# A change to a kernel

A Trainium2 kernel in raw Bass. Each change is traced through the code before it is run; then its result is given, and at the end why.

## The inputs

The reference program's inputs, by name, type and shape:

~~~text
x: float32 [4, 512, 256]
ctx_1024: float32 [4, 512, 256]
mask_Bx1x1xS2_if0: int32 [4, 1, 1, 512]
g_xattn: float32 [1]
g_ffn: float32 [1]
L0_xattn_wq: float32 [256, 256]
L0_xattn_bq: float32 [256]
L0_xattn_wk: float32 [256, 256]
L0_xattn_bk: float32 [256]
L0_xattn_wv: float32 [256, 256]
L0_xattn_bv: float32 [256]
L0_xattn_gqw: float32 [512, 1]
L0_xattn_gkw: float32 [512, 1]
L0_xattn_wo: float32 [256, 256]
L0_xattn_bo: float32 [256]
L0_ffn_Wq: float32 [256, 256]
L0_ffn_bq: float32 [256]
L0_ffn_Wk: float32 [256, 256]
L0_ffn_bk: float32 [256]
L0_ffn_Wv: float32 [256, 256]
L0_ffn_bv: float32 [256]
L0_ffn_Wo: float32 [256, 256]
L0_ffn_bo: float32 [256]
L0_ffn_router_w: float32 [256, 1]
L0_ffn_router_b: float32 [1]
L0_ffn_W1: float32 [4, 256, 1024]
L0_ffn_b1: float32 [4, 1024]
L0_ffn_W2: float32 [4, 1024, 256]
L0_ffn_b2: float32 [4, 256]
L0_ffn_ln1_g: float32 [256]
L0_ffn_ln1_b: float32 [256]
L0_ffn_ln2_g: float32 [256]
L0_ffn_ln2_b: float32 [256]
~~~

## The kernel

This version passes the check below. Parts that the changes do not touch are left out, as marked.

~~~python
import numpy as np
import concourse.bass as bass
from concourse import mybir
from contextlib import ExitStack
fp32 = mybir.dt.float32
fp32r = mybir.dt.float32r
int32 = mybir.dt.int32
uint32 = mybir.dt.uint32
ALU = mybir.AluOpType
ACT = mybir.ActivationFunctionType
AX = mybir.AxisListType
def gated_block_kernel(nc, x, ctx, g_xattn, g_ffn, wq, bq, wk, bk, wv, bv, gqw, gkw, wo, bo,
                       Wq, Bq, Wk, Bk, Wv, Bv, Wo, Bo, router_w, router_b, W1, b1, W2, b2,
                       ln1_g, ln1_b, ln2_g, ln2_b, out):
    B, S, D = x.shape
    H = 16
    DH = D // H
    E, _, F = W1.shape
    P = 128
    TT = S // P
    KD = D // P
    NT = B * TT
    NTOK = B * S
    NF = F // P
    EPS = 1e-5
    SCALE = DH ** -0.5
    G = 4
# ... lines 28 to 34 stand in the diff
    m_dram = nc.dram_tensor("m_dram", (2, 32, 4, 32), fp32, kind="Internal").ap()
    res_dram = nc.dram_tensor("res_dram", (NTOK, D), fp32, kind="Internal").ap()
    tok_dram = nc.dram_tensor("tok_dram", (NTOK, 2 * D), fp32, kind="Internal").ap()
    xf_dram, x1_dram = tok_dram[:, 0:D], tok_dram[:, D:2 * D]
    es = ExitStack()
    with es:
        def sb(name, shape, dt=fp32):
            return es.enter_context(nc.sbuf_tensor(name, shape, dt))
# ... lines 43 to 48 left out
        rows_bc = sb("rows_bc", [P, 9, D])
        BO, BO2, BV, G1, B1, RW, G2, B2, GRW = range(9)
        b1_col = sb("b1_col", [P, E * NF])
# ... lines 52 to 55 left out
        gsum = sb("gsum", [P, 4])
        bG = sb("bG", [P, 2 * KD])
        gqw_col, cols = columns[:, 0:TT], columns[:, TT:TT + 5 * KD].rearrange("p (i k) -> p i k", k=KD)
        ident = sb("ident", [P, P])
# ... lines 60 to 80 left out
        dots, means, rstds = sb("dots", [P, NT]), sb("means", [P, NT]), sb("rstds", [P, NT])
        keys = sb("keys", [P, NT])
        b2_bc = sb("b2_bc", [P, E, D])
        with ExitStack() as attention:
# ... lines 85 to 96 left out
            QS = att("QS", [P, H // 2, S], fp32r)
            KS = att("KS", [P, H // 2, S], fp32r)
# ... lines 99 to 104 left out
        xin, cin = xc[:, 0:TT, :], xc[:, TT:2 * TT, :]
        xT, cT = xcT[:, 0:KD, :], xcT[:, KD:2 * KD, :]
        oT = oC[:, 0:KD, :]
        W2_sb = [xc, xcT[:, :, :].rearrange("p k (h d) -> p (k h) d", d=D), oC[:, :, :].rearrange("p k (h d) -> p (k h) d", d=D), w_first]
        hid = t_a[:, :, :].rearrange("p t d -> p (t d)").rearrange("p (r f n) -> p r f n", r=2, f=2)
        W1_lo = sb("W1_lo", [P, E * KD, F], fp32r)
# ... lines 111 to 120 stand in the diff
        not_first = sb("not_first", [P, E, NT])
        least = sb("least", [P, E])
        thresholds = sb("thresholds", [P, NTOK // SLOT])
        lo_is, hi_is = sb("lo_is", [P, P]), sb("hi_is", [P, COLS])
        token_id = sb("token_id", [P, NT])
        slot_x = sb("slot_x", [P, SA, 2 * D])
# ... lines 127 to 133 stand in the diff
        ids, load_ids = sb("ids", [P, SA + COLS], int32), sb("load_ids", [P, COLS], int32)
        ids_now, load_next_ids = sb("ids_now", [P, SA], int32), sb("load_next_ids", [P, SA], int32)
        r_int, r_int2 = sb("r_int", [P, NT], int32), sb("r_int2", [P, NT], int32)
        r_f = sb("r_f", [P, NT])
        onehot, upto, place = sb("onehot", [P, E, NT]), sb("upto", [P, E, NT]), sb("place", [P, E, NT])
        n_over = sb("n_over", [P, E, NTOK // SLOT])
        n_slots, ends, base = sb("n_slots", [P, E]), sb("ends", [P, E]), sb("base", [P, E])
        ends_i = sb("ends_i", [P, E], int32)
# ... lines 142 to 144 left out
        amax = [psum(f"amax{i}", [P, 512]) for i in range(3)]
        sc, side = [[psum(f"{n}{i}", [P, 512]) for i in range(2)] for n in ("sc", "side")]
        pv = psum("pv", [P, 512])
        BANKS = side + sc + amax + [pv]
        OUT_BANKS = sc + side
        SEMS = {}
        def sems(names):
            return [SEMS.setdefault(n, sem(n)) for n in names.split()]
# ... lines 153 to 155 left out
        pool_ready, stack_ready, v1_ready, consts_ready, gates_ready = sems("pool_ready stack_ready v1_ready consts_ready gates_ready")
# ... lines 157 to 162 left out
        xT_done, cT_done, sT_done, hi_done, lo_done, v_done, max_done, mneg_done, mT_done = sems(
            "xT_done cT_done sT_done hi_done lo_done v_done max_done mneg_done mT_done")
        m_stored, x1_stored, res_stored, xf_stored, r_loaded = sems("m_stored x1_stored res_stored xf_stored r_loaded")
        m_loaded, qk_stored, stack_loaded = sems("m_loaded0 m_loaded1"), sems("qk_stored0 qk_stored1 qk_stored2 qk_stored3"), sems("stack0 stack1 stack2 stack3")
        sc_full, exp_done, pv_done, av_done, rec_done, an_done, aT_done = sems("sc_full exp_done pv_done av_done rec_done an_done aT_done")
        r_done, dot_done, xn_done, xfm_done, xf_done, keys_ready = sems("r_done dot_done xn_done xfm_done xf_done keys_ready")
        w2_loaded, route_step, onehot_done, counts_full, ends_ready, tok_id = sems(
            "w2_loaded route_step onehot_done counts_full ends_ready tok_id")
        x1_kept, x1_held, slot_ids, slot_free, xb_ready, slot_out, out_stored, slot_T, slot_xh, slot_xT_done = sems(
# ... lines 172 to 186 stand in the diff
            return (sc + side)[u % 4] if u >= WIDE else sc[u % 2]
        def maximum_of(m):
            return m // 16, m // 8 % 2, m // 2 % 4, 1 - m % 2
        def rows_of(c, n):
            return slice(64 * c, 64 * c + n)
        UNITS = 16 * G
# ... lines 193 to 216 left out
        EARLY = [(w, part) for w in (0, 1, 3) for part in range(2)]
        SPLITS = {202 + 4 * i: i for i in range(2 * 3)}
        SECOND_LAYERS = {144 + 10 * i: i for i in range(2 * E)}
        END = B * UNITS
# ... lines 221 to 229 left out
        def at(table, u):
# ... lines 231 to 359 left out
        def pool_program(pool):
# ... lines 361 to 401 left out
            def residual(b):
                pool.wait_ge(sT_full, b * 2 + 2)
                for t in range(TT):
                    nc.gpsimd.tensor_tensor(t_a[:, t, :], t_a[:, t, :], rows_bc[:, BO2, :], ALU.add).then_inc(res_done, 1)
                pool.wait_ge(res_done, b * TT + TT)
                pool.dma_start(token_rows(res_dram, b), t_a[:, :, :]).then_inc(res_stored, 16)
# ... lines 408 to 442 left out
            def split_early(w, part):
                n = (KD, NF)[w % 2] // 2
                whole, high, low = [t[:, part * n:(part + 1) * n, :] for t in expert_weights(w)]
                if (w, part) == EARLY[0][:2]:
                    pool.wait_ge(w_early, EARLY_LOADS * 16)
                    pool.wait_ge(pv_done, (B - 1) * 16)
                    for j in range(4):
                        pool.wait_ge(qk_stored[j], B * 16)
                nc.gpsimd.tensor_copy(high, whole).then_inc(early_split, 1)
# ... lines 452 to 468 stand in the diff
                pool.wait_ge(rec_done, b * G + g + 1)
                wait(pool, aT_done, b * 2 + g // 2)
                nc.gpsimd.tensor_tensor(an[:, :, g % 2, :], av_v[:, :, 0:DH], rec[:, :].unsqueeze(2).broadcast_to([P, S // 32, DH]), ALU.mult).then_inc(an_done, 1)
            for u in range(END + OVER):
                for b, what in at(GPSIMD, u):
                    if what[0] == "an":
# ... lines 475 to 482 left out
                        store_x1(b)
                    elif what == "residual":
                        residual(b)
                    elif what == "ln2":
                        ffn_scale(b)
                    elif what == "xf":
# ... lines 489 to 502 stand in the diff
            for v, first in ((gqw.rearrange("s o -> (s o)"), 0), (bq, 4), (bk, 6), (bv, 8), (Bq, 10), (Bk, 12)):
                n = v.shape[0] // P
                act.dma_start(column_rows[first:first + n, :], v.rearrange("(k p) -> k p", p=P)).then_inc(columns_loaded, 16)
            act.dma_start(w_sb["wv"][:, :, :], wv.rearrange("(k p) n -> p k n", p=P)).then_inc(wv_loaded, 16)
            act.wait_ge(columns_full, 1)
            nc.scalar.activation(columns[:, :], amax[2][:, 0:14], ACT.Identity).then_inc(columns_done, 1)
            def side_work(task, i, b):
                bank = BANKS[bank_of(task, i, b)]
# ... lines 511 to 556 left out
        def dve_program(dve):
# ... lines 558 to 726 left out
            for task, i in (("gv", 0), ("V", 0), ("Q", 0), ("V", 1), ("Q", 1)):
                side_work(task, i, 1)
            for m in range(16, AHEAD):
                row_maximum(m)
            side_work("Y", 0, 1)
# ... lines 732 to 745 stand in the diff
            tail_dve(dve)
        def pe_program(pe):
            last_use = [None] * len(BANKS)
            def transposes(bank, src, c, full, ready=None, b=0):
                for t in range(TT):
                    if ready is not None and c == 0:
                        pe.wait_ge(ready, t + 1 + b * TT)
                    last = nc.tensor.transpose(bank[:, t * P:(t + 1) * P], src[:, t, c * P:(c + 1) * P], ident[:, :])
                last.then_inc(full, 1)
            def features_out(bank, w, c, src, k, full):
                last = nc.tensor.matmul(bank[:, :], w[:, k, c * P:(c + 1) * P], src[:, k, :], start=(k == 0), stop=(k == KD - 1))
                if k == KD - 1:
                    last.then_inc(full, 1)
            def tokens_out(bank, w, j, src, tt, full):
                t = 2 * j + tt
                for k in range(KD):
                    last = nc.tensor.matmul(bank[:, tt * D:(tt + 1) * D], src[:, k, t * P:(t + 1) * P], w[:, k, :], start=(k == 0), stop=(k == KD - 1))
                if tt == 1:
                    last.then_inc(full, 1)
            def side_work(task, i, half, b):
                bank = BANKS[bank_of(task, i, b)]
# ... lines 767 to 776 left out
                elif task == "gv":
                    pe.wait_ge(xT_done, b * 2 + 2)
                    pe.wait_ge(csum_done, b * 2 + 2)
                    for a, (w, s) in enumerate((("wq", xsum), ("wk", csum))):
                        for c in range(KD):
                            for k in range(KD):
                                last = nc.tensor.matmul(bank[:, a * KD + c:a * KD + c + 1], w_sb[w][:, k, c * P:(c + 1) * P], s[:, k:k + 1], start=(k == 0), stop=(k == KD - 1))
# ... lines 784 to 821 left out
            def weighted_values(r):
# ... lines 823 to 828 left out
                for hh in range(HG):
                    pair, c = pair_of(g % G, hh)
                    last = nc.tensor.matmul(pv[32 * hh:32 * hh + 32, :], V1[b % 2][:, kc, 8 * c + pair, :],
# ... lines 832 to 873 left out
            for u in range(END + OVER):
                if u % 2 == 0:
                    for c in range(2):
                        if u + c < END:
                            score(u + c)
                        if u + c + AHEAD < END:
                            score_for_maxima(u + c + AHEAD)
                r = u - (PV_AFTER_WIDE if u >= WIDE else PV_AFTER)
                if r % 4 == 0 and 0 <= r < END:
                    weighted_values(r // 4)
                for b, (task, i, half) in at(BLOCKS, u):
# ... lines 885 to 890 stand in the diff
            for k in range(KD):
                pe.wait_ge(aT_done, (B - 1) * 2 + k + 1)
                for t in range(TT):
                    last = nc.tensor.matmul(OUT_BANKS[t][:, 0:D], aT[:, k, t * P:(t + 1) * P], w_sb["Wo"][:, k, :], start=(k == 0), stop=(k == KD - 1))
                    if k == KD - 1:
                        last.then_inc(last_O, 1)
                    if k == KD - 1 and t >= 1 and t + 1 < TT:
                        plus_residual(t + 1)
                if k == 0:
# ... lines 900 to 908 stand in the diff
                return [W1_sb[:, e * KD:(e + 1) * KD, :], W1_hi[e][:, :, :], W1_lo[:, e * KD:(e + 1) * KD, :]]
            return [W2_sb[e][:, :, :], W2_hi[e][:, :, :], W2_lo[:, e * NF:(e + 1) * NF, :]]
# ... lines 911 to 917 stand in the diff
        def split_weights(eng, ops, done, which):
            for w in which:
# ... lines 920 to 937 stand in the diff
                nc.gpsimd.tensor_tensor(rstd[0][:, 0:SA], var_eps[:, 0:SA], mhalf[:, 0:SA], ALU.pow).then_inc(slot_rstd, 1)
            def send(n):
                for a in range(SA):
                    pool.wait_ge(slot_out, n * SA + a + 2)
                    pool.sem_inc(pool_passed, 1)
                    nc.gpsimd.indirect_dma_start(out_rows, bass.IndirectOffsetOnAxis(ap=ids_now[:, a:a + 1], axis=0), slot_z[:, a, :], None,
                                                 bounds_check=NTOK - 1, oob_is_err=False).then_inc(out_stored, 16)
# ... lines 945 to 947 left out
            def next_out(n):
                sent(n)
                nc.gpsimd.tensor_copy(ids_now[:, :], ids[:, bass.ds(n * SA, SA)]).then_inc(slot_ids, 1)
                pool.wait_ge(slot_ids, n * 2 + 2)
                pool.sem_inc(pool_passed, 1)
            def keep_x1(n):
                nc.gpsimd.tensor_copy(slot_x1[:, :, :], next_x1[:, :, :]).then_inc(x1_kept, 1)
            def hold_x1(n):
# ... lines 956 to 963 stand in the diff
                        pool.sem_inc(pool_passed, 1)
                    hold_x1(i)
                    nc.gpsimd.tensor_copy(load_next_ids[:, :], load_ids[:, bass.ds(i * SA + SA, SA)]).then_inc(slot_ids, 1)
                    pool.wait_ge(slot_ids, i * 2 + 1)
                    pool.sem_inc(pool_passed, 1)
                    pool.wait_ge(x1_held, i + 1)
                    pool.sem_inc(pool_passed, 1)
# ... lines 971 to 977 left out
                    send(i)
            keep_x1(end)
            pool.sem_inc(slot_ids, 1)
            finish(end)
            next_out(end)
# ... lines 983 to 1014 stand in the diff
            dve.wait_ge(bn_done, B * 3 * TT)
            step = [0]
            def link(ins):
                step[0] += 1
                ins.then_inc(route_step, 1)
                dve.wait_ge(route_step, step[0])
            link(nc.vector.scalar_tensor_tensor(keys[:, :], means[:, :], gsum[:, 2:3], dots[:, :], ALU.mult, ALU.subtract))
# ... lines 1022 to 1026 left out
            dve.wait_ge(pool_ready, POOL_CONSTS + 2)
            link(nc.vector.tensor_tensor(r_f[:, :], r_int[:, :], keys[:, :], ALU.is_gt))
            link(nc.vector.tensor_tensor(r_int2[:, :], r_int[:, :], r_f[:, :], ALU.subtract))
            link(nc.vector.tensor_scalar(r_int[:, :], r_int2[:, :], E - 1, None, ALU.bitwise_and))
            nc.vector.tensor_tensor(onehot[:, :, :], r_int[:, :].unsqueeze(1).broadcast_to([P, E, NT]), expert_id[:, :].unsqueeze(2).broadcast_to([P, E, NT]), ALU.is_equal).then_inc(onehot_done, 1)
            for t in range(TT):
                nc.vector.scalar_tensor_tensor(t_r[:, t, :], OUT_BANKS[t][:, 0:D], mv[2][:, t, 0:1], rows_bc[:, G1, :], ALU.subtract, ALU.mult).then_inc(xg1_done, 1)
# ... lines 1034 to 1039 stand in the diff
            link(nc.vector.tensor_tensor_scan(ends[:, :], ones[:, 0:E], n_slots[:, :], 0.0, ALU.mult, ALU.add))
            nc.vector.tensor_copy(ends_i[:, :], ends[:, :]).then_inc(ends_ready, 1)
            nc.vector.tensor_tensor(place[:, :, :], upto[:, :, :], pv[:, 0:E * NT].rearrange("p (e t) -> p e t", e=E), ALU.add).then_inc(route_step, 1)
            step[0] += 1
            link(nc.vector.tensor_tensor(base[:, :], ends[:, :], n_slots[:, :], ALU.subtract))
            link(nc.vector.scalar_tensor_tensor(place[:, :, :], base[:, :].unsqueeze(2).broadcast_to([P, E, NT]), float(SLOT), place[:, :, :], ALU.mult, ALU.add))
            link(nc.vector.tensor_tensor(place[:, :, :], place[:, :, :], onehot[:, :, :], ALU.mult))
# ... lines 1047 to 1051 left out
            def low_hot(t):
                nc.vector.tensor_tensor(lo_hot[:, t:t + 4, :], lo_is[:, :].unsqueeze(1).broadcast_to([P, 4, P]), lo_i[:, t:t + 4].unsqueeze(2).broadcast_to([P, 4, P]), ALU.is_equal).then_inc(hot_done, 1)
            low_hot(0)
            dve.wait_ge(hot_done, 1)
            nc.vector.tensor_tensor(hi_hot[:, 1, :, :], hi_hot[:, 0, :, :].bitcast(fp32), token_id[:, :].unsqueeze(2).broadcast_to([P, NT, COLS]), ALU.mult).then_inc(hot_done, 1)
            for t in range(1, TT):
                low_hot(4 * t)
# ... lines 1059 to 1071 stand in the diff
                nc.vector.tensor_tensor(low, hid[:, q % 2, :, :], high.bitcast(fp32), ALU.subtract).then_inc(hid_split, 1)
            def residual(n):
                dve.wait_ge(xb_ready, n + 1)
                dve.wait_ge(slot_out, n * SA + 1)
                dve.wait_ge(y_full, n + 1)
                nc.vector.tensor_tensor(slot_y[:, 0, :], amax[0][:, 0:D], slot_xb[:, 0, :], ALU.add).then_inc(z_step, 1)
# ... lines 1078 to 1087 stand in the diff
                    nc.vector.bn_stats(stats[:, a, :], slot_y[:, a, :]).then_inc(z_step, 1)
                dve.wait_ge(z_step, n * 8 + 4)
                dve.sem_inc(dve_passed, 1)
                for a in range(SA):
                    nc.vector.bn_aggr(mv[0][:, a, :], stats[:, a, :]).then_inc(slot_mv, 1)
                dve.wait_ge(slot_mv, n * SA + SA)
                nc.vector.tensor_scalar(var_eps[:, 0:SA], mv[0][:, 0:SA, 1], EPS, None, ALU.add).then_inc(slot_ve, 1)
            def layernorm(n):
                dve.wait_ge(slot_rstd, n + 1)
                for a in range(SA):
                    nc.vector.tensor_scalar(slot_y[:, a, :], slot_y[:, a, :], mv[0][:, a, 0:1], rstd[0][:, a:a + 1], ALU.subtract, ALU.mult).then_inc(z_step, 1)
                for a in range(SA):
                    dve.wait_ge(z_step, n * 8 + 5 + a)
                    nc.vector.tensor_tensor(slot_y[:, a, :], slot_y[:, a, :], rows_bc[:, G2, :], ALU.mult).then_inc(z_step, 1)
                    if a == 0:
                        dve.wait_ge(x1_kept, n + 1)
# ... lines 1104 to 1165 stand in the diff
                for k, (xp, wp) in steps:
                    w = (W1_hi[e][:, k, f * P:(f + 1) * P], W1_lo[:, e * KD + k, f * P:(f + 1) * P])[wp]
                    last = nc.tensor.matmul(hid_bank[f % 4], w, slot_xT[:, xp, k, :], start=((k, (xp, wp)) == steps[0]), stop=((k, (xp, wp)) == steps[-1]))
                last.then_inc(hid_full, 1)
            def down(e, i, f):
                pe.wait_ge(hid_split, i * (NF // 2) + f // 2 + 3)
                if f == 0:
                    pe.wait_ge(y_free, i + 1)
                for a in range(SA):
                    for xp, wp in PARTS:
                        w = (W2_hi[e][:, f, :], W2_lo[:, e * NF + f, :])[wp]
# ... lines 1177 to 1194 stand in the diff
            for a in range(SA):
                pe.wait_ge(slot_xa[a], end * 16 + 16)
        block = es.enter_context(nc.Block())
        @block.sync
        def _(sp):
            sp_program(sp)
        @block.gpsimd
        def _(pool):
            pool_program(pool)
        @block.scalar
        def _(act):
            act_program(act)
        @block.vector
        def _(dve):
            dve_program(dve)
        @block.tensor
        def _(pe):
# ... lines 1212 to 1231 left out
~~~

## The check

Each version is built for the chip and then run in the instruction-level simulator with its race detector on. The run must end, and the outputs must be finite and agree with the reference within bounds. A version can fail by a data race, a semaphore race, a deadlock, NaN or inf, wrong values, a read of memory that it has not written, or a refusal by the build. The simulator fills memory that was never written with NaN and refuses most reads of bytes that still belong to an earlier tile.

## Change 1, to the kernel above

~~~diff
--- before.py
+++ after.py
@@ -28,7 +28,9 @@
     HG = H // G
     SLOT = 256
     SA = SLOT // P
-    MAXS = NTOK // SLOT + E
+    MAXS = NTOK // SLOT + E + 1
+    FIRST = (B - 1) * TT
+    FIRST_BASE = -2 * NTOK
     COLS = (MAXS + 1) * SA
     PAD = 2 * NTOK
     qk_dram = nc.dram_tensor("qk_dram", (4, 2, P, S), fp32, kind="Internal").ap()
@@ -111,10 +113,11 @@
         W2_lo = sb("W2_lo", [P, E * NF, D], fp32r)
         W1_hi = [sb(f"W1_hi{e}", [P, KD, F], fp32r) for e in range(1, E)]
         hid_hi, hid_lo = sb("hid_hi", [P, NF, SLOT], fp32r), sb("hid_lo", [P, NF, SLOT], fp32r)
-        lo_hot = hid_hi[:, :, :].rearrange("p f n -> p (f n)").rearrange("p (t n) -> p t n", n=P)
+        first_lo_hot = hid_lo[:, 0:FIRST * P // SLOT, :].rearrange("p f n -> p (f n)").rearrange("p (t n) -> p t n", n=P)
         W1_hi.insert(0, sb("W1_hi0", [P, KD, F], fp32r))
         slot_xT = sb("slot_xT", [P, 2, KD, SLOT], fp32r)
         W2_hi = [sb(f"W2_hi{e}", [P, NF, D], fp32r) for e in range(E)]
+        lo_hot = W2_hi[E - 1][:, :, :].rearrange("p f n -> p (f n)").rearrange("p (t n) -> p t n", n=P)
         before = sb("before", [P, P])
         ones = sb("ones", [P, P])
         expert_id = sb("expert_id", [P, E])
@@ -127,7 +130,14 @@
         slot_z = sb("slot_z", [P, SA, D])
         slot_xb = sb("slot_xb", [P, SA, D])
         slot_y = sb("slot_y", [P, SA, D])
-        no_rows = sb("no_rows", [P, SA])
+        no_rows = sb("no_rows", [P, 2 * SA])
+        first_small = slot_z[:, :, :].rearrange("p a d -> p (a d)")
+        def first_row(i, n=FIRST):
+            return first_small[:, FIRST * i:FIRST * i + n]
+        first_keys, first_f, first_onehot, first_upto, first_place, first_pos, first_hi = [first_row(i) for i in range(7)]
+        first_int, first_int2, first_pos_i, first_lo = [first_row(i).bitcast(int32) for i in range(7, 11)]
+        first_hi_hot, first_id_hot = [r.rearrange("p (t n) -> p t n", n=SA) for r in (first_row(11, SA * FIRST), slot_xT[:, 1, 0, 0:SA * FIRST])]
+        first_hi_is, first_fill, first_ids = first_row(16, SA), first_row(17, 1), first_row(18, SA).bitcast(int32)
         slot_x1, next_x1 = sb("slot_x1", [P, SA, D]), sb("next_x1", [P, SA, D])
         hi_hot = sb("hi_hot", [P, 2, NT, COLS], fp32r)
         hi_f = sb("hi_f", [P, NT])
@@ -172,15 +182,16 @@
             "x1_kept x1_held slot_ids slot_free xb_ready slot_out out_stored slot_T slot_xh slot_xT_done")
         slot_xa = sems("slot_xa0 slot_xa1")
         hot_done, ids_full, ids_ready = sems("hot_done ids_full ids_ready")
-        hid_full, hid_done, hid_split, slot_mv, slot_ve, slot_rstd, z_step, y_full, y_free, w_high, w_split_dve, last_O, xr_done, w_early, xg1_done, x1b_done, early_split, xf_last, ids0_ready = sems(
-            "hid_full hid_done hid_split slot_mv slot_ve slot_rstd z_step y_full y_free w_high w_split_dve last_O xr_done w_early xg1_done x1b_done early_split xf_last ids0_ready")
+        hid_full, hid_done, hid_split, slot_mv, slot_ve, slot_rstd, z_step, y_full, y_free, w_high, w_split_dve, last_O, xr_done, w_early, xg1_done, x1b_done, early_split, xf_last, first_step, first_done, first_counts, first_hot, first_full, first_ready = sems(
+            "hid_full hid_done hid_split slot_mv slot_ve slot_rstd z_step y_full y_free w_high w_split_dve last_O xr_done w_early xg1_done x1b_done early_split xf_last first_step first_done first_counts first_hot first_full first_ready")
         av_v = av[:, :].rearrange("p (n d) -> p n d", d=32)
         pool_passed, dve_passed = sems("pool_passed dve_passed")
         W_LOADS2 = 3 + 16
         EARLY_CONSTS, CONSTS = 6, 11
         POOL_CONSTS = 7
         EARLY_LOADS, W2_LOADS = KD + 2 * 2, (E - 1) * KD + 2 * (E - 2) + 2
-        TOK_CONSTS = 6
+        TOK_CONSTS = 7
+        ROUTE_FIRST = 232
         def pair_of(g, hh):
             return 2 * g + hh // 2, hh % 2
         def score_bank(u):
@@ -452,17 +463,17 @@
                 pool.wait_ge(early_split, 2 * EARLY.index((w, part)) + 1)
                 nc.gpsimd.tensor_tensor(low, whole, high.bitcast(fp32), ALU.subtract).then_inc(early_split, 1)
             def routing_constants():
-                pool.wait_ge(sc_full, END)
-                for t, pattern, base_id, per_row in ((thresholds, [[SLOT, NTOK // SLOT]], 0, 0), (lo_is, [[1, P]], 0, 0),
-                                                     (hi_is, [[P, COLS]], 0, 0), (token_id, [[P, NT]], -PAD, 1), (expert_id, [[1, E]], 0, 0)):
-                    nc.gpsimd.iota(t[:, :], pattern, base=base_id, channel_multiplier=per_row, allow_small_or_imprecise_dtypes=True).then_inc(tok_id, 1)
+                pool.wait_ge(sc_full, (B - 1) * UNITS + UNITS // 2)
+                for t, pattern, base_id, per_row in ((first_hi_is, [[P, SA]], FIRST_BASE, 0), (thresholds[:, :], [[SLOT, NTOK // SLOT]], 0, 0), (lo_is[:, :], [[1, P]], 0, 0),
+                                                     (hi_is[:, :], [[P, COLS]], 0, 0), (token_id[:, :], [[P, NT]], -PAD, 1), (expert_id[:, :], [[1, E]], 0, 0)):
+                    nc.gpsimd.iota(t, pattern, base=base_id, channel_multiplier=per_row, allow_small_or_imprecise_dtypes=True).then_inc(tok_id, 1)
                 nc.gpsimd.memset(ones[:, :], 1.0).then_inc(pool_ready, 1)
                 nc.gpsimd.memset(before[:, :], 0.0).then_inc(pool_ready, 1)
                 nc.gpsimd.memset(not_first[:, :, :], 1.0).then_inc(pool_ready, 1)
                 nc.gpsimd.memset(least[:, :], 1.0).then_inc(pool_ready, 1)
                 pool.wait_ge(pool_ready, POOL_CONSTS)
                 nc.gpsimd.memset(not_first[:, :, 0], 0.0).then_inc(pool_ready, 1)
-                nc.gpsimd.memset(least[:, 0:1], 2.0).then_inc(pool_ready, 1)
+                nc.gpsimd.memset(least[:, 0:1], 3.0).then_inc(pool_ready, 1)
                 nc.gpsimd.affine_select(out=before[:, :], in_=before[:, :], compare_op=ALU.is_gt, fill=-1.0,
                                         base=0, pattern=[[1, P]], channel_multiplier=-1).then_inc(tok_id, 1)
             def normalised(b, g):
@@ -489,14 +500,20 @@
                         ffn_input(b)
                 if u in SPLITS:
                     split_early(*EARLY[SPLITS[u]])
-            routing_constants()
+                if u == ROUTE_FIRST - 5:
+                    routing_constants()
+                if u == ROUTE_FIRST + 11:
+                    pool.wait_ge(x1_stored, B * 16)
+                    pool.wait_ge(xf_stored, (B - 1) * 16)
+                    pool.wait_ge(first_ready, 1)
+                    load_rows(slot_x, tok_dram[0:(B - 1) * S, :], first_ids, slot_xa)
+            pool.wait_ge(sc_full, END)
             pool.wait_ge(pv_done, B * 16)
-            pool.wait_ge(x1_stored, B * 16)
+            for a in range(2 * SA):
+                pool.dma_start(no_rows[:, a:a + 1], router_b.partition_broadcast(P)).then_inc(out_stored, 16)
             for a in range(SA):
-                pool.dma_start(no_rows[:, a:a + 1], router_b.partition_broadcast(P)).then_inc(out_stored, 16)
-            nc.gpsimd.iota(ids[:, 0:SA], [[0, SA]], base=PAD, channel_multiplier=0).then_inc(ids0_ready, 1)
-            nc.gpsimd.memset(slot_z[:, :, :], 0.0).then_inc(ids0_ready, 1)
-            nc.gpsimd.memset(next_x1[:, :, :], 0.0).then_inc(ids0_ready, 1)
+                pool.wait_ge(slot_xa[a], 16)
+            nc.gpsimd.tensor_copy(next_x1[:, :, :], slot_x[:, :, D:2 * D]).then_inc(x1_held, 1)
             ffn_scale(B - 1)
             tail_pool(pool)
         def act_program(act):
@@ -732,14 +749,26 @@
             for u in range(END + OVER):
                 if u + AHEAD < END:
                     row_maximum(u + AHEAD)
+                if u == ROUTE_FIRST:
+                    first_expert(dve)
+                elif u == ROUTE_FIRST + 2:
+                    first_places(dve)
+                elif u == ROUTE_FIRST + 8:
+                    first_rows(dve)
                 for b, tasks in at(VECTOR, u):
                     for task, i in tasks:
                         side_work(task, i, b)
             dve.wait_ge(mv_done[1], B * TT)
+            dve.sem_inc(hid_split, 2)
+            dve.sem_inc(xb_ready, 1)
             for t in range(TT):
                 dve.wait_ge(last_O, t + 1)
                 bn[0] += 1
                 nc.vector.bn_stats(stats[:, t, :], OUT_BANKS[t][:, 0:D]).then_inc(bn_done, 1)
+                if t == 1:
+                    x_low(dve, 0)
+                if t == 2:
+                    add_bias(dve, 0, 0)
             side_work("r", TT, B - 1)
             for t in range(TT):
                 side_work("dot", t, B - 1)
@@ -885,6 +914,10 @@
                     side_work(task, i, half, b)
                 if u in (0, 2):
                     fill(BANKS[7], 1)
+                if u == ROUTE_FIRST + 2:
+                    count_first(pe)
+                elif u == ROUTE_FIRST + 6:
+                    place_first(pe)
             def plus_residual(t):
                 nc.tensor.matmul(OUT_BANKS[t][:, 0:D], ident[:, :], t_r[:, t, :], start=False, stop=False)
             pe.wait_ge(exp_done, END)
@@ -900,9 +933,14 @@
                     pe.wait_ge(r_loaded, B * 16)
                     plus_residual(0)
                     plus_residual(1)
+                    transpose_x(pe, 0)
             tail_pe(pe)
         hid_bank = [bank[:, 0:SLOT] for bank in (sc[0], sc[1], amax[2], side[1])]
         PARTS = ((0, 0), (1, 0), (0, 1))
+        def first_hid_bank(f):
+            return amax[1 + f // 2 % 2][:, f % 2 * SLOT:(f % 2 + 1) * SLOT]
+        def x_bank(n):
+            return amax[2] if isinstance(n, int) and n == 0 else side[0]
         def expert_weights(w):
             e = w // 2
             if w % 2 == 0:
@@ -911,7 +949,7 @@
         def expert_slots(eng):
             first = 0
             for e in range(E):
-                end = eng.value_load(ends_i[0:1, e:e + 1], min_val=e + 2, max_val=MAXS - (E - 1 - e))
+                end = eng.value_load(ends_i[0:1, e:e + 1], min_val=e + 3, max_val=MAXS - (E - 1 - e))
                 yield e, first, end
                 first = end
         LATE = (2, 4, 5, 6, 7)
@@ -920,18 +958,20 @@
                 whole, high, low = expert_weights(w)
                 eng.wait_ge(w_high, LATE.index(w) + 1)
                 ops.tensor_tensor(low, whole, high.bitcast(fp32), ALU.subtract).then_inc(done, 1)
+        def load_rows(to, dram, at, s):
+            for a in range(SA):
+                nc.gpsimd.indirect_dma_start(to[:, a, :], None, dram, bass.IndirectOffsetOnAxis(ap=at[:, a:a + 1], axis=0)).then_inc(s[a], 16)
         def tail_pool(pool):
-            def load_rows(to, dram, at, s):
-                for a in range(SA):
-                    nc.gpsimd.indirect_dma_start(to[:, a, :], None, dram, bass.IndirectOffsetOnAxis(ap=at[:, a:a + 1], axis=0)).then_inc(s[a], 16)
             for t in range(TT):
                 pool.wait_ge(xr_done, t + 1)
                 nc.gpsimd.tensor_tensor(t_r[:, t, :], t_r[:, t, :], rows_bc[:, B1, :], ALU.add).then_inc(xf_done, 1)
             pool.wait_ge(xf_stored, (B - 1) * 16)
             pool.wait_ge(xf_last, 32)
             pool.wait_ge(ids_ready, 2)
-            load_rows(slot_x, tok_dram, load_ids, slot_xa)
-            pool.wait_ge(ids0_ready, 3)
+            pool.wait_ge(x1_held, 1)
+            pool.wait_ge(xb_ready, 2)
+            pool.wait_ge(slot_T, 1)
+            load_rows(slot_x, tok_dram, load_ids[:, SA:2 * SA], slot_xa)
             def finish(n):
                 pool.wait_ge(slot_ve, n + 1)
                 pool.sem_inc(pool_passed, 1)
@@ -956,8 +996,13 @@
                 pool.wait_ge(x1_kept, n + 1)
                 pool.sem_inc(pool_passed, 1)
                 nc.gpsimd.tensor_copy(next_x1[:, :, :], slot_x[:, :, D:2 * D]).then_inc(x1_held, 1)
+            pool.wait_ge(out_stored, 2 * SA * 16)
+            pool.sem_inc(slot_free, 1)
+            pool.sem_inc(x1_kept, 1)
+            pool.sem_inc(slot_ids, 2)
+            pool.sem_inc(slot_rstd, 1)
             for e, first, end in expert_slots(pool):
-                with pool.Fori(first, end) as i:
+                with pool.Fori(1 if e == 0 else first, end) as i:
                     keep_x1(i)
                     for a in range(SA):
                         pool.wait_ge(slot_xa[a], i * 16 + 16)
@@ -983,32 +1028,88 @@
             send(end)
             sent(end + 1)
         def tail_act(act):
+            act.wait_ge(res_stored, B * 16)
+            act.sem_inc(hid_done, 4)
+            def x_high(n):
+                act.wait_ge(slot_T, n + 1)
+                nc.scalar.activation(slot_xT[:, 0, :, :].rearrange("p k n -> p (k n)"), (x_bank(n))[:, :], ACT.Identity).then_inc(slot_xh, 1)
+            def weights_high(which):
+                for w in which:
+                    whole, high, low = expert_weights(w)
+                    nc.scalar.activation(high, whole, ACT.Identity).then_inc(w_high, 1)
+            def rectify(e, i, f, bank):
+                q = f // 2
+                act.wait_ge(hid_split, i * (NF // 2) + q + 1)
+                bias = b1_col[:, e * NF + f:e * NF + f + 1]
+                nc.scalar.activation(hid[:, q % 2, f % 2, :], bank, ACT.Relu, bias=bias)
+                nc.scalar.activation(hid_hi[:, f, :], bank, ACT.Relu, bias=bias).then_inc(hid_done, 1)
+            def rectify_first(q):
+                act.wait_ge(hid_full, 2 * q + 2)
+                for f in (2 * q, 2 * q + 1):
+                    rectify(0, 0, f, first_hid_bank(f))
             act.wait_ge(w2_loaded, W2_LOADS * 16)
             act.wait_ge(pv_done, B * 16)
-            for w in LATE:
-                whole, high, low = expert_weights(w)
-                nc.scalar.activation(high, whole, ACT.Identity).then_inc(w_high, 1)
+            weights_high(LATE[0:1])
+            x_high(0)
+            weights_high(LATE[1:2])
+            rectify_first(0)
+            rectify_first(1)
             act.wait_ge(keys_ready, B)
             for t in range(TT):
                 act.wait_ge(xg1_done, t + 1)
                 nc.scalar.activation(t_r[:, t, :], t_r[:, t, :], ACT.Identity, scale=rstds[:, (B - 1) * TT + t:(B - 1) * TT + t + 1]).then_inc(xr_done, 1)
-            act.wait_ge(res_stored, B * 16)
+            weights_high(LATE[2:4])
+            rectify_first(2)
+            rectify_first(3)
+            act.wait_ge(ids_full, 1)
+            weights_high(LATE[4:5])
             act.wait_ge(ends_ready, 1)
-            act.sem_inc(hid_done, 4)
-            def x_high(n):
-                act.wait_ge(slot_T, n + 1)
-                nc.scalar.activation(slot_xT[:, 0, :, :].rearrange("p k n -> p (k n)"), side[0][:, :], ACT.Identity).then_inc(slot_xh, 1)
-            x_high(0)
+            x_high(1)
             for e, first, end in expert_slots(act):
-                with act.Fori(first, end) as i:
+                with act.Fori(1 if e == 0 else first, end) as i:
                     for f in range(NF):
-                        q = f // 2
                         act.wait_ge(hid_full, i * NF + f + 1)
-                        act.wait_ge(hid_split, i * (NF // 2) + q + 1)
-                        bias = b1_col[:, e * NF + f:e * NF + f + 1]
-                        nc.scalar.activation(hid[:, q % 2, f % 2, :], hid_bank[f % 4], ACT.Relu, bias=bias)
-                        nc.scalar.activation(hid_hi[:, f, :], hid_bank[f % 4], ACT.Relu, bias=bias).then_inc(hid_done, 1)
+                        rectify(e, i, f, hid_bank[f % 4])
                     x_high(i + 1)
+        def x_low(dve, n):
+            dve.wait_ge(slot_xh, n + 1)
+            nc.vector.tensor_tensor(slot_xT[:, 1, :, :].rearrange("p k n -> p (k n)"), x_bank(n)[:, :], slot_xT[:, 0, :, :].bitcast(fp32).rearrange("p k n -> p (k n)"), ALU.subtract).then_inc(slot_xT_done, 1)
+        def add_bias(dve, e, n):
+            for a in range(SA):
+                dve.wait_ge(slot_xa[a], n * 16 + 16)
+            nc.vector.tensor_tensor(slot_xb[:, :, :], slot_x[:, :, 0:D], b2_bc[:, e:e + 1, :].broadcast_to([P, SA, D]), ALU.add).then_inc(xb_ready, 1)
+        def first_link(dve, ins, value):
+            ins.then_inc(first_step, 1)
+            dve.wait_ge(first_step, value)
+        def first_expert(dve):
+            dve.wait_ge(keys_ready, B - 1)
+            dve.wait_ge(dot_done, (B - 1) * (TT + 1))
+            dve.wait_ge(tok_id, TOK_CONSTS)
+            dve.wait_ge(pool_ready, POOL_CONSTS + 2)
+            first_link(dve, nc.vector.scalar_tensor_tensor(first_keys, means[:, 0:FIRST], gsum[:, 2:3], dots[:, 0:FIRST], ALU.mult, ALU.subtract), 1)
+            first_link(dve, nc.vector.scalar_tensor_tensor(first_keys, first_keys, -1.0, rstds[:, 0:FIRST], ALU.mult, ALU.mult), 2)
+            nc.vector.tensor_scalar(first_int, first_keys, gsum[:, 3:4], None, ALU.add).then_inc(first_step, 1)
+            first_link(dve, nc.vector.tensor_scalar(first_keys, first_keys, gsum[:, 3:4], None, ALU.add), 4)
+            first_link(dve, nc.vector.tensor_tensor(first_f, first_int, first_keys, ALU.is_gt), 5)
+            first_link(dve, nc.vector.tensor_tensor(first_int2, first_int, first_f, ALU.subtract), 6)
+            first_link(dve, nc.vector.tensor_scalar(first_int, first_int2, E - 1, None, ALU.bitwise_and), 7)
+            nc.vector.tensor_tensor(first_onehot, first_int, expert_id[:, 0:1].broadcast_to([P, FIRST]), ALU.is_equal).then_inc(first_done, 1)
+        def first_places(dve):
+            dve.wait_ge(first_counts, 1)
+            first_link(dve, nc.vector.tensor_tensor_scan(first_upto, ones[:, 0:FIRST], amax[0][:, FIRST:2 * FIRST], 0.0, ALU.mult, ALU.add), 8)
+            first_link(dve, nc.vector.tensor_tensor(first_place, first_upto, amax[0][:, 0:FIRST], ALU.add), 9)
+            first_link(dve, nc.vector.scalar_tensor_tensor(first_pos, first_place, float(FIRST_BASE), first_onehot, ALU.add, ALU.mult), 10)
+            first_link(dve, nc.vector.tensor_copy(first_pos_i, first_pos), 11)
+            first_link(dve, nc.vector.tensor_scalar(first_lo, first_pos_i, P - 1, None, ALU.bitwise_and), 12)
+            nc.vector.tensor_tensor(first_lo_hot, lo_is[:, :].unsqueeze(1).broadcast_to([P, FIRST, P]), first_lo.unsqueeze(2).broadcast_to([P, FIRST, P]), ALU.is_equal).then_inc(first_hot, 1)
+            first_link(dve, nc.vector.tensor_tensor(first_hi, first_pos, first_lo, ALU.subtract), 13)
+            first_link(dve, nc.vector.tensor_tensor(first_hi_hot, first_hi_is.unsqueeze(1).broadcast_to([P, FIRST, SA]), first_hi.unsqueeze(2).broadcast_to([P, FIRST, SA]), ALU.is_equal), 14)
+            nc.vector.tensor_tensor(first_id_hot, first_hi_hot, token_id[:, 0:FIRST].unsqueeze(2).broadcast_to([P, FIRST, SA]), ALU.mult).then_inc(first_hot, 1)
+            first_link(dve, nc.vector.tensor_scalar(first_fill, first_upto[:, FIRST - 1:FIRST], -1.0, float(SLOT), ALU.mult, ALU.add), 15)
+            first_link(dve, nc.vector.tensor_scalar(first_fill, first_fill, 0.0, None, ALU.max), 16)
+        def first_rows(dve):
+            dve.wait_ge(first_full, 1)
+            nc.vector.tensor_scalar(first_ids, amax[1][:, 0:SA], float(PAD), float((B - 1) * S - 1), ALU.add, ALU.min).then_inc(first_ready, 1)
         def tail_dve(dve):
             dve.wait_ge(keys_ready, B)
             dve.wait_ge(dot_done, B * (TT + 1))
@@ -1034,6 +1135,7 @@
             dve.wait_ge(counts_full, 1)
             count = pv[:, E * NT:2 * E * NT].rearrange("p (e t) -> p e t", e=E)
             link(nc.vector.tensor_tensor_scan(upto[:, :, :].rearrange("p e t -> p (e t)"), not_first[:, :, :].rearrange("p e t -> p (e t)"), pv[:, E * NT:2 * E * NT], 0.0, ALU.mult, ALU.add))
+            link(nc.vector.tensor_scalar(upto[:, 0, FIRST:NT], upto[:, 0, FIRST:NT], first_fill, None, ALU.add))
             link(nc.vector.tensor_tensor(n_over[:, :, :], thresholds[:, :].unsqueeze(1).broadcast_to([P, E, NTOK // SLOT]), upto[:, :, NT - 1:NT].broadcast_to([P, E, NTOK // SLOT]), ALU.is_lt))
             link(nc.vector.reduce_sum(n_slots[:, :], n_over[:, :, :], AX.X))
             link(nc.vector.tensor_tensor(n_slots[:, :], n_slots[:, :], least[:, :], ALU.max))
@@ -1059,13 +1161,6 @@
             dve.wait_ge(ids_full, 1)
             nc.vector.tensor_scalar(load_ids[:, :], pv[:, 0:COLS], float(PAD), float(NTOK - 1), ALU.add, ALU.min).then_inc(ids_ready, 1)
             nc.vector.tensor_scalar(ids[:, SA:SA + COLS], pv[:, 0:COLS], float(PAD), None, ALU.add).then_inc(ids_ready, 1)
-            dve.wait_ge(slot_xa[0], 16)
-            split_weights(dve, nc.vector, w_split_dve, (2,))
-            dve.wait_ge(w2_loaded, W2_LOADS * 16)
-            dve.sem_inc(hid_split, 2)
-            def x_low(n):
-                dve.wait_ge(slot_xh, n + 1)
-                nc.vector.tensor_tensor(slot_xT[:, 1, :, :].rearrange("p k n -> p (k n)"), side[0][:, :], slot_xT[:, 0, :, :].bitcast(fp32).rearrange("p k n -> p (k n)"), ALU.subtract).then_inc(slot_xT_done, 1)
             def split_hidden(i, q):
                 dve.wait_ge(hid_done, i * NF + 2 * q + 2 + 4)
                 high, low = [h[:, 2 * q:2 * q + 2, :] for h in (hid_hi, hid_lo)]
@@ -1078,10 +1173,6 @@
                 nc.vector.tensor_tensor(slot_y[:, 1, :], amax[1][:, 0:D], slot_xb[:, 1, :], ALU.add).then_inc(y_free, 1)
                 dve.wait_ge(y_free, n + 1)
                 dve.sem_inc(z_step, 1)
-            def add_bias(e, n):
-                for a in range(SA):
-                    dve.wait_ge(slot_xa[a], n * 16 + 16)
-                nc.vector.tensor_tensor(slot_xb[:, :, :], slot_x[:, :, 0:D], b2_bc[:, e:e + 1, :].broadcast_to([P, SA, D]), ALU.add).then_inc(xb_ready, 1)
             def slot_stats(n):
                 for a in range(SA):
                     dve.wait_ge(z_step, n * 8 + 2)
@@ -1104,62 +1195,88 @@
                         dve.wait_ge(slot_free, n + 1)
                     dve.wait_ge(z_step, n * 8 + 7 + a)
                     nc.vector.tensor_tensor(slot_z[:, a, :], slot_y[:, a, :], slot_x1[:, a, :], ALU.add).then_inc(slot_out, 1)
-            dve.sem_inc(xb_ready, 1)
-            add_bias(0, 0)
-            x_low(0)
+            split_hidden(0, 0)
+            split_hidden(0, 1)
+            dve.wait_ge(w2_loaded, W2_LOADS * 16)
+            split_weights(dve, nc.vector, w_split_dve, (2,))
+            split_hidden(0, 2)
+            split_hidden(0, 3)
+            split_weights(dve, nc.vector, w_split_dve, (4,))
+            x_low(dve, 1)
             for done, n in ((slot_out, 1 + SA), (y_free, 1), (z_step, 8), (slot_mv, SA), (slot_ve, 1)):
                 dve.sem_inc(done, n)
             for e, first, end in expert_slots(dve):
                 if e == 0:
-                    first = 1
-                    split_weights(dve, nc.vector, w_split_dve, (4,))
-                    split_hidden(0, 0)
+                    residual(1)
+                    add_bias(dve, 0, 1)
+                    split_hidden(1, 0)
+                    slot_stats(1)
                     split_weights(dve, nc.vector, w_split_dve, (5,))
-                    split_hidden(0, 1)
-                    split_hidden(0, 2)
+                    split_hidden(1, 1)
+                    split_hidden(1, 2)
                     split_weights(dve, nc.vector, w_split_dve, (6,))
-                    split_hidden(0, 3)
-                    x_low(1)
+                    layernorm(1)
+                    split_hidden(1, 3)
+                    x_low(dve, 2)
                     split_weights(dve, nc.vector, w_split_dve, (7,))
-                    dve.wait_ge(slot_rstd, 1)
-                with dve.Fori(first, end) as i:
+                with dve.Fori(2 if e == 0 else first, end) as i:
                     residual(i)
-                    add_bias(e, i)
+                    add_bias(dve, e, i)
                     split_hidden(i, 0)
                     slot_stats(i)
                     split_hidden(i, 1)
                     split_hidden(i, 2)
                     layernorm(i)
                     split_hidden(i, 3)
-                    x_low(i + 1)
+                    x_low(dve, i + 1)
             residual(end)
             slot_stats(end)
             layernorm(end)
+        def transpose_x(pe, n):
+            for a in range(SA):
+                pe.wait_ge(slot_xa[a], n * 16 + 16)
+                for k in range(KD):
+                    last = nc.tensor.transpose(x_bank(n)[:, k * SLOT + a * P:k * SLOT + (a + 1) * P], slot_x[:, a, k * P:(k + 1) * P], ident[:, :])
+            last.then_inc(slot_T, 1)
+        def count_first(pe):
+            pe.wait_ge(max_done, END)
+            pe.wait_ge(tok_id, TOK_CONSTS)
+            pe.wait_ge(first_done, 1)
+            nc.tensor.matmul(amax[0][:, 0:FIRST], before[:, :], first_onehot, start=True, stop=True)
+            nc.tensor.matmul(amax[0][:, FIRST:2 * FIRST], ones[:, :], first_onehot, start=True, stop=True).then_inc(first_counts, 1)
+        def place_first(pe):
+            pe.wait_ge(first_hot, 2)
+            for t in range(FIRST):
+                last = nc.tensor.matmul(amax[1][:, 0:SA], first_lo_hot[:, t, :], first_id_hot[:, t, :], start=(t == 0), stop=(t == FIRST - 1))
+            last.then_inc(first_full, 1)
         def tail_pe(pe):
-            def keep_busy(n):
-                for _ in range(n):
-                    nc.tensor.matmul(amax[0][:, :], ident[:, :], rows_bc[:, G2:G2 + 2, :].rearrange("p o d -> p (o d)"), start=True, stop=True)
-            keep_busy(4)
-            pe.wait_ge(tok_id, TOK_CONSTS)
+            def up_first(q):
+                if q >= 2:
+                    pe.wait_ge(hid_done, 4 + 2 * (q - 2) + 2)
+                for f in (2 * q, 2 * q + 1):
+                    steps = [(k, part) for k in range(KD) for part in PARTS]
+                    for k, (xp, wp) in steps:
+                        w = (W1_hi[0][:, k, f * P:(f + 1) * P], W1_lo[:, k, f * P:(f + 1) * P])[wp]
+                        last = nc.tensor.matmul(first_hid_bank(f), w, slot_xT[:, xp, k, :], start=((k, (xp, wp)) == steps[0]), stop=((k, (xp, wp)) == steps[-1]))
+                    last.then_inc(hid_full, 1)
+            pe.wait_ge(early_split, 2 * len(EARLY))
+            pe.wait_ge(slot_xT_done, 1)
+            up_first(0)
+            up_first(1)
             pe.wait_ge(onehot_done, 1)
             oh = onehot[:, :, :].rearrange("p e t -> p (e t)")
             nc.tensor.matmul(pv[:, 0:E * NT], before[:, :], oh, start=True, stop=True)
             nc.tensor.matmul(pv[:, E * NT:2 * E * NT], ones[:, :], oh, start=True, stop=True).then_inc(counts_full, 1)
-            keep_busy(7)
+            up_first(2)
             for t in range(NT):
                 if t % 4 == 0:
                     pe.wait_ge(hot_done, (3, 4, 5, 6)[t // 4])
                 last = nc.tensor.matmul(pv[:, 0:COLS], lo_hot[:, t, :], hi_hot[:, 1, t, :], start=(t == 0), stop=(t == NT - 1))
             last.then_inc(ids_full, 1)
+            up_first(3)
             pe.wait_ge(w2_loaded, W2_LOADS * 16)
             pe.wait_ge(ends_ready, 1)
             pe.sem_inc(y_full, 1)
-            def transpose_x(n):
-                for a in range(SA):
-                    pe.wait_ge(slot_xa[a], n * 16 + 16)
-                    for k in range(KD):
-                        last = nc.tensor.transpose(side[0][:, k * SLOT + a * P:k * SLOT + (a + 1) * P], slot_x[:, a, k * P:(k + 1) * P], ident[:, :])
-                last.then_inc(slot_T, 1)
             def up(e, i, f):
                 pe.wait_ge(hid_done, i * NF + f + 1)
                 steps = [(k, part) for k in range(KD) for part in PARTS]
@@ -1177,18 +1294,22 @@
                         last = nc.tensor.matmul(amax[a][:, 0:D], (hid_hi, hid_lo)[xp][:, f, a * P:(a + 1) * P], w, start=(f == 0 and (xp, wp) == PARTS[0]), stop=(f == NF - 1 and (xp, wp) == PARTS[-1]))
                 if f == NF - 1:
                     last.then_inc(y_full, 1)
-            keep_busy(4)
-            transpose_x(0)
+            pe.wait_ge(hid_done, 4 + 6)
+            for f in range(NF - 2):
+                down(0, 0, f)
+            transpose_x(pe, 1)
+            for f in range(NF - 2, NF):
+                down(0, 0, f)
             for e, first, end in expert_slots(pe):
                 wait(pe, early_split, 2 * len(EARLY))
                 wait(pe, w_split_dve, (0, 1, 3, 5)[e])
-                with pe.Fori(first, end) as i:
+                with pe.Fori(1 if e == 0 else first, end) as i:
                     pe.wait_ge(slot_xT_done, i + 1)
                     for f in range(NF):
                         up(e, i, f)
                         if f >= 4:
                             down(e, i, f - 4)
-                    transpose_x(i + 1)
+                    transpose_x(pe, i + 1)
                     for f in range(NF - 4, NF):
                         down(e, i, f)
             pe.wait_ge(slot_free, end + 2)
~~~

### Trace

1. The diff in order, no judgement.
 - `MAXS` grows by one; `FIRST`, `FIRST_BASE` are new.
 - `first_lo_hot` aliases `hid_lo`; `lo_hot` moves from `hid_hi` to `W2_hi[E - 1]`.
 - `no_rows` doubles; small routing tiles are carved from `slot_z`, and `first_id_hot` from `slot_xT`.
 - `ids0_ready` goes, six `first_*` semaphores arrive, `TOK_CONSTS` is 7.
 - Pool: `routing_constants` moves to u = 227; slot 0 is gathered at u = 243; `least` is 3; `next_x1` is copied from `slot_x`.
 - DVE: `first_expert`, `first_places`, `first_rows` run at u = 232, 234, 240; `x_low(dve, 0)` and `add_bias(dve, 0, 0)` run inside the last statistics loop.
 - PE: `count_first`, `place_first`, an early `transpose_x(pe, 0)`, `up_first`, and a peeled `down(0, 0, f)`.
 - ACT: `x_high(0)`, `rectify_first` and `x_high(1)` are peeled. Loops start at 1 (DVE at 2), with semaphore credits instead of trip 0.

2. Sizes. `k * SLOT` inside a 512-column bank gives KD = 2, D = 256. `(3, 4, 5, 6)[t // 4]` fits NT = 16, TT = 4, B = 4, so FIRST = 12. The q range 0 to 3 gives NF = 8, and the tables of four give E = 4. `slot_z` holds 512 words per partition; the highest row, `first_row(18, SA)`, ends at word 218. `first_lo_hot` takes 6 * 256 = 1536 = 12 * 128. `lo_hot` takes 8 * 256 = 2048 = 16 * 128. All fit.

3. Is the early placement the same as the final one? `before` is -1 on the selected triangle, so `first_upto` plus that product is a zero-based rank. `FIRST_BASE` is -4096, and `first_hi_is` is {-4096, -3968}; ranks 0 to 255 match, while other experts have pos 0 and match nothing. With 100 early rows, `first_fill` is 156, and the last batch's expert 0 rows start at rank 256. With 300, the fill is 0. Empty rows load row 1535, and their store id is 4096, above the bound `NTOK - 1`. Placement agrees.

4. Does MAXS cover the padding? Three minimum slots for expert 0 plus at most ten for the other three make 13 = 8 + 4 + 1. COLS is 28; the largest load slice ends at 28 and `ids` holds 30 columns. Closed.

5. Credits for the skipped Pool trip. `out_stored` gets four DMAs, 64, and Pool waits for all 64. `x1_kept` starts at 1, so `keep_x1(1)` brings the 2 that `hold_x1(1)` waits for. `slot_ids` starts at 2; the copies give 3 and 4, as `i * 2 + 1` and `n * 2 + 2` ask. `slot_xa` is 16 after slot 0 and 32 after slot 1. These counts match.

6. Can the second gather overwrite live `slot_x`? Pool waits `x1_held` 1, `xb_ready` 2 (one credit and `add_bias(dve, 0, 0)`), and `slot_T` 1. Those are the copy, bias and transpose readers, so all three are covered.

7. Is `lo_hot` safe from ACT's write of `W2_hi[3]`? ACT has `act.wait_ge(ids_full, 1)` before `weights_high(LATE[4:5])`, and `ids_full` comes from the last matmul that reads `lo_hot`. `first_lo_hot` is read before `first_full`, which DVE awaits in `first_rows` before any `split_hidden`. Both close. The attention tiles under these addresses, AHEAD and the side-work tables are left out, so early reuse of that region cannot be settled.

8. Banks in the peeled slot. `transpose_x(pe, 0)` fills `amax[2]`; `x_low(dve, 0)` reads it and gives `slot_xT_done` 1, which PE awaits before `up_first(0)`. `up_first(2)` waits `hid_done` 6, which is ACT's credit of 4 plus two rectified blocks; `up_first(3)` waits 8. ACT's q = 0, 1 need `hid_split` 1, 2, met by DVE's credit of 2. The hidden chain of slot 0 progresses through q = 3, since DVE's `split_hidden(0, 0)` yields 3, `split_hidden(0, 1)` 4, and so on to 6.

9. PE next reaches
 `pe.wait_ge(hid_done, 4 + 6)`
 `for f in range(NF - 2): down(0, 0, f)`
 `transpose_x(pe, 1)`.
 With f = 0, `down` executes `pe.wait_ge(hid_split, 3)`, met, and then `pe.wait_ge(y_free, i + 1)`, which is `y_free` >= 1. Who raises `y_free` to 1? The printed increments are the credit `(y_free, 1)` in the DVE list and the `.then_inc(y_free, 1)` in `residual(n)`. The wait in `residual(1)` for 2 agrees with exactly one credit plus its own increment.

10. Where is that credit in DVE's program order? After the four `split_hidden(0, q)` and weights 2 and 4 comes `x_low(dve, 1)`, and only then the `for done, n in (... (y_free, 1) ...)` loop. `residual(1)` comes later still. `x_low(dve, 1)` begins `dve.wait_ge(slot_xh, 2)`. At this point `slot_xh` is 1, from `x_high(0)`.

11. Can `slot_xh` reach 2 otherwise? ACT's `x_high(1)` starts with `act.wait_ge(slot_T, 2)`. `slot_T` is 1 after `transpose_x(pe, 0)`; its second increment is the last transpose of `transpose_x(pe, 1)`. In PE's stream that follows `down(0, 0, 0)` to `down(0, 0, 5)`, the first of which is held in step 9. The Trainium skill's PSUM page says matmuls start and complete in program order, and the tensor engine page limits reordering to weight loads, so the transpose cannot pass the held matmul.

12. The cycle: PE waits `y_free` 1 from DVE; DVE waits `slot_xh` 2 from ACT; ACT waits `slot_T` 2 from PE. Could an unseen line supply the credit? The old tail gave it before its loop, ahead of any dependence on a `down`, and the `n + 1` waits of `residual` would lose their meaning with an extra one. Pool's tail, as printed, never touches `y_free`. Nothing printed breaks the cycle, and it involves no timing or data.

13. Other waits briefly: `y_full` gets PE's credit of 1 before the peel and `down(0, 0, 7)` would make it 2 for `residual(1)`, which is consistent but unreachable. `up` in trip 1 would reuse `amax[2]` after `hid_split` 6, so that reuse would be ordered.

14. The possible race over freed attention memory rests on unseen addresses. The three-engine cycle follows from printed order on every schedule, before any routed row is stored. The forecast is a stall in the tail, at PE's first `down(0, 0, 0)`.

Verdict before the run: it deadlocks (chance of passing: 4 in 100).

### Result

The version deadlocked.

~~~text
DeadlockException: Deadlock detected!
simulate(): machine quiescent with 42 timeline(s) still parked — deadlock:
  core 0 I-2095: parked on SemWait { wait: SyncWait { sync_type: semaphore, id: 203, ant_name: Some("slot_T"), wait_mode: sem_ge_imm, wait_value: Some(2), wait_reg: None }, receive_overhead_ns: 8 }
  core 0 I-3700: parked on SemWait { wait: SyncWait { sync_type: semaphore, id: 204, ant_name: Some("slot_xh"), wait_mode: sem_ge_imm, wait_value: Some(2), wait_reg: None }, receive_overhead_ns: 7 }
  core 0 I-6185: parked on SemWait { wait: SyncWait { sync_type: semaphore, id: 219, ant_name: Some("y_free"), wait_mode: sem_ge_imm, wait_value: Some(1), wait_reg: None }, receive_overhead_ns: 29 }
[cut]
~~~

## Trying a fix

Steps 9 to 12 found it: the message's y_free wait for 1 is PE's first down, slot_xh for 2 is DVE's x_low(dve, 1), and slot_T for 2 is ACT's x_high(1). The credit placed behind x_low must come before it. The message is cut after these three.

~~~diff
--- before.py
+++ after.py
@@ -1203,7 +1203,7 @@
             split_hidden(0, 3)
             split_weights(dve, nc.vector, w_split_dve, (4,))
-            x_low(dve, 1)
             for done, n in ((slot_out, 1 + SA), (y_free, 1), (z_step, 8), (slot_mv, SA), (slot_ve, 1)):
                 dve.sem_inc(done, n)
+            x_low(dve, 1)
             for e, first, end in expert_slots(dve):
                 if e == 0:
~~~

The credit now needs nothing from a down, so PE can pass `down(0, 0, 0)`, reach `transpose_x(pe, 1)` and release ACT, then DVE. All totals stay the same, and `hid_done` 10 already covers the last ACT read of `amax[1]`. `residual(1)` still waits for `y_full` 2. The remaining risk is a race or wrong value in the left-out lines, chiefly over reused attention memory, which the deadlock may have hidden. Chance of passing: 80 in 100.

The patched version passed the check.

The run confirms that the moved credit loop breaks the cycle, and no fault in the left-out lines showed in the simulator; the patched version was not run on a chip. The patch cures the fault and keeps the whole change. PE's first `down` still waits behind DVE's four `split_hidden(0, q)` calls and the splits of weights 2 and 4.

## Why change 1 failed

The code decides the case: a credit in an engine's stream is not given until the waits ahead of it pass. The Trainium skill's PSUM page adds that matmuls start and complete in program order. Before the change the credits stood behind `x_low(0)`, which needed ACT's `x_high(0)` and through it PE's `transpose_x(0)`, and no `down` stood ahead of that transpose on PE. A chip would hang on the same cycle (not run).

The trace in hindsight. The forecast was right, and by the real cause. Steps 9 to 12 decided it, and they hold. The result settles step 12's question whether an unseen line could supply the credit: `y_free` is parked at wait value 1. Step 7 left reuse of attention memory open because the addresses are left out; the patched version keeps those lines and met no fault in the simulator, which does not settle the chip. Step 13's counts for `y_full` and `hid_split` fit the patched version.

To carry over. When the first trip of a pipelined loop is peeled on several engines, find where each initial semaphore credit stands in its engine's stream, and check that no wait ahead of it depends, directly or through other engines, on work that stands behind the wait for that credit. A wait on work that does not need that credit is safe, as `split_hidden(0, q)` ahead of the credits shows in the patched version.
